# A change to a kernel

A Trainium2 kernel in raw Bass. Each change is traced through the code before it is run; then its result is given, and at the end why.

## The inputs

From the reference program:

~~~python
kernel_name = 'mk_gnn_ffn_d2_gnn_r8_5d7cdc'
~~~

The reference program's inputs, by name, type and shape:

~~~text
x: float32 [1250, 1024]
src: int32 [21250]
dst: int32 [21250]
L0_gnn_W_self0: float32 [1024, 1024]
L0_gnn_W_neigh0: float32 [1024, 1024]
L0_gnn_b0: float32 [1024]
L0_gnn_W_self1: float32 [1024, 1024]
L0_gnn_W_neigh1: float32 [1024, 1024]
L0_gnn_b1: float32 [1024]
L0_ffn_G1_R: float32 [1, 32, 4, 32]
L0_ffn_G2_R: float32 [4, 16, 1, 16]
L0_ffn_G1_I: float32 [1, 32, 4, 32]
L0_ffn_G2_I: float32 [4, 16, 1, 16]
L0_ffn_bias_real: float32 [512]
L0_ffn_bias_imag: float32 [512]
L1_gnn_W: float32 [1024, 1024]
L1_gnn_a: float32 [1, 2048]
L1_ffn_norm_weight: float32 [1024]
L1_ffn_router_weight: float32 [8, 1024]
L1_ffn_gate_up_weight: float32 [8, 704, 1024]
L1_ffn_down_weight: float32 [8, 1024, 352]
L1_ffn_residual_alpha: float32 []
~~~

## The kernel

This version passes the check below. Parts that the changes do not touch are left out, as marked.

~~~python
import numpy as np
import concourse.bass as bass
from concourse import mybir
from contextlib import ExitStack
F32 = mybir.dt.float32
F32R = mybir.dt.float32r
ALU = mybir.AluOpType
ACT = mybir.ActivationFunctionType
AX = mybir.AxisListType
N, P, D = 1250, 125, 1024
T, K, H = N // P, D // 128, D // 2
BASE = 16512
W_BYTES = K * D * 4
DG = D + 2
G_BYTES = -(-T * DG * 4 // 32) * 32
RAW_AT = 0
WH_AT = RAW_AT + W_BYTES
WL_AT = WH_AT + W_BYTES
GH_AT = WL_AT + W_BYTES
GL_AT = GH_AT + G_BYTES
LOCAL_AT = GL_AT + G_BYTES
# ... lines 22 to 27 stand in the diff
    def __call__(self, name, shape, dt=F32):
        size = 2 if dt == mybir.dt.float16 else 4
        for s in shape[1:]:
            size *= s
        t = self.nc.alloc_sbuf_tensor_at(f"{self.name}_{name}", shape, dt, offset=BASE + self.at)
        self.at += -(-size // 32) * 32
        return t
class Consts:
    SLOTS = 4
    def __init__(self, nc):
        place = Map(nc, CONST_AT, "const")
        self.ident = place("ident", [128, 128])
        self.square = place("square", [128, 128], mybir.dt.int32)
        self.power, self.eps = place("power", [P, 1]), place("eps", [P, 1])
        self.dinv = place("dinv", [P, T])
        self.raw = Map(nc, RAW_AT, "const")("raw", [128, self.SLOTS, D])
        self.raw_loaded = [nc.alloc_semaphore(f"const_raw_loaded{i}") for i in range(self.SLOTS)]
    def load_slice(self, eng, w, n):
        slot = n % self.SLOTS
        rows = w[n % K * 128:(n % K + 1) * 128, :]
# ... lines 48 to 50 left out
LANDED = 32
def move_rows(eng, to, rows, landed):
    for part in (slice(0, 112), slice(112, P)):
        eng.dma_start(to[part], rows[part]).then_inc(landed, 16)
def load_counts(eng, counts, counts_by_src, done, t):
    move_rows(eng, counts[:, :, :].bitcast(F32), counts_by_src[bass.ds(t, 1), :, :, :].rearrange("o s k d -> (o s) k d"), done)
class Dense:
    SLOTS = Consts.SLOTS
    UNFOLDED = 3
    def __init__(self, nc, const, ctx, weights, wh, wl, gh, gl, counts, scores):
        self.nc, self.const, self.weights = nc, const, weights
        self.wh, self.wl, self.gh, self.gl, self.scores = wh, wl, gh, gl, scores
        bank = lambda s: ctx.enter_context(nc.psum_tensor(f"dense_{s}", [128, 512], F32))
        self.own = [[bank(f"own{u}{j}") for j in range(2)] for u in range(2)]
        self.agg = [[bank(f"agg{u}{j}") for j in range(2)] for u in range(2)]
        self.turned = [self.agg[0][r][:, 0:4 * P].rearrange("p (k n) -> p k n", n=P) for r in range(2)]
        local = Map(nc, RAW_AT, "dense")
        self.raw, self.raw_loaded = const.raw, const.raw_loaded
        local.at += 4 * D * self.SLOTS
        self.unfold_at = local.at
        self.bias_row = local("bias_row", [P, D])
        self.x_own = local("x_own", [P, D])
        self.mean = [local(f"mean{j}", [P, H]) for j in range(2)]
        self.y = local("y", [P, D])
        assert local.at <= WH_AT, local.at
        local = Map(nc, self.unfold_at, "dense")
        self.att_row = local("att_row", [P, 2, D])
        self.products = [local(f"products{j}", [P, 2, H]) for j in range(2)]
        assert local.at <= WH_AT, local.at
        local = Map(nc, LOCAL_AT, "dense")
        self.counts = [counts, Map(nc, local.at, "dense")("counts", [P, T, P], F32R)]
        self.xt = [local(f"xt{u}", [128, 2, K, P], F32R) for u in range(2)]
        self.x = [local(f"x{u}", [P, D]) for u in range(2)]
        self.ident = const.ident[0:P, 0:P]
        self.power, self.eps, self.dinv = const.power, const.eps, const.dinv
        self.waits = local("waits", [P, 1])
        self.stats = [local(f"stats{u}", [P, 12]) for u in range(2)]
        self.moments = [local(f"moments{u}", [P, 2]) for u in range(2)]
        self.rstd = [local(f"rstd{u}", [P, 1]) for u in range(2)]
        self.score_parts = local("score_parts", [P, 2, 2, 2])
        assert local.at <= HANDED_AT, local.at
        local = Map(nc, GL_AT, "dense_ffn")
        local.at = GL_AT + G_BYTES - 6 * 4 * D
        self.ffn_bias = local("bias_row", [P, D])
        self.biased = [local(f"biased{u}", [P, D]) for u in range(2)]
        self.xn = local("xn", [P, D])
        self.ffn_y = [local(f"y{u}", [P, D]) for u in range(2)]
# ... lines 98 to 100 left out
    def __init__(self, nc, d, name, index, before):
        sem = lambda s: nc.alloc_semaphore(f"{name}_{s}")
        self.d, self.index, self.before = d, index, before
        self.next_unfolded = index + 1 == d.UNFOLDED
        self.high, self.low, self.used = sem("w_high"), sem("w_low"), sem("w_used")
# ... lines 106 to 125 left out
    def __init__(self, nc, d, name, index, before, xt_in, counts_by_src, counts_loaded, bias, residual, out):
        sem = lambda s: nc.alloc_semaphore(f"{name}_{s}")
        self.d, self.before, self.after = d, before, None
        if before is not None:
            before.after = self
        self.xt_in, self.counts_by_src, self.counts_loaded = xt_in, counts_by_src, counts_loaded
        self.bias, self.residual, self.out = bias, residual, out
        self.w = WeightSlices(nc, d, name, index, before.w if before is not None else None)
        self.once = sem("once")
        self.xt_loaded = sem("xt_loaded")
        self.x_loaded = sem("x_loaded")
        self.own_ready = sem("own_ready")
        self.w.last_used = self.own_ready
        self.agg_ready = sem("agg_ready")
        self.mean_scaled = sem("mean_scaled")
        self.x_biased = sem("x_biased")
        self.mean_ready = sem("mean_ready")
        self.y_ready = sem("y_ready")
        self.y_stored = sem("y_stored")
# ... lines 145 to 155 left out
        def loads_of(t, first, side=None):
# ... lines 157 to 276 left out
        def neighbours(t, u, first, pair=None):
# ... lines 278 to 335 left out
class Project:
    def __init__(self, nc, d, name, index, before, rows, result, normalize=False, relu=False, xt_out=None,
                 bias=None, out=None, score_w=None, counts_ahead=None, unfold=None):
        sem = lambda s: nc.alloc_semaphore(f"{name}_{s}")
        self.d, self.before, self.after = d, before, None
        before.after = self
        self.rows, self.result, self.normalize, self.relu = rows, result, normalize, relu
        self.xt_out, self.bias, self.out, self.score_w = xt_out, bias, out, score_w
        self.counts_ahead, self.unfold = counts_ahead, unfold
        self.w = WeightSlices(nc, d, name, index, before.w)
        self.x_loaded = [sem(f"x_loaded{u}") for u in range(2)]
        self.xt_high = sem("xt_high")
        self.xt_low = sem("xt_low")
        if xt_out is not None:
            self.xt_stored = [sem(f"xt_stored{u}") for u in range(2)]
        if normalize:
            self.stats_ready = sem("stats_ready")
            self.moments_ready = sem("moments_ready")
            self.rstd_ready = sem("rstd_ready")
            self.var_eps = sem("var_eps")
            self.xn_ready = sem("xn_ready")
        self.turned_ready = sem("turned_ready")
        self.acc_ready = sem("acc_ready")
        self.w.last_used = self.acc_ready
        if result != "residual":
            self.acc_high = sem("acc_high")
            self.acc_free = sem("acc_free")
        if result != "split":
            self.extra = sem("extra")
        if result == "scores":
            self.scored = sem("scored")
            self.score_ready = sem("score_ready")
        if result == "residual":
            self.biased_ready = sem("biased_ready")
            self.y_ready = sem("y_ready")
            self.y_stored = [sem(f"y_stored{u}") for u in range(2)]
        if unfold is not None:
            self.unfold_zeroed = sem("unfold_zeroed")
            self.trains_loaded = sem("trains_loaded")
            self.unfold_step = sem("unfold_step")
            self.unfold_stored = sem("unfold_stored")
# ... lines 377 to 404 left out
    def sync(self, sp):
        def step(pair, u):
# ... lines 407 to 409 left out
        if isinstance(self.before, Aggregate):
# ... lines 411 to 415 left out
            step(0, 1)
            self.before.out_stored(sp, T - 1)
        else:
            step(0, 0)
# ... lines 420 to 425 stand in the diff
        if isinstance(self.after, Project):
# ... lines 427 to 469 left out
    def unfold_all(self, pool):
        C, B, E = 4, 32, 16
        KT, HB = H // 128, B // 2
        train1, train2, w_out = self.unfold
        local = Map(self.d.nc, self.d.unfold_at, "unfold")
        first = local("first", [128, 2, KT, C, B])
# ... lines 476 to 537 left out
    def scalar(self, act):
# ... lines 539 to 549 left out
        if self.result == "scores":
            for u in range(2):
                act.wait_ge(self.before.y_stored[u], LANDED * (T // 2))
        self.result_high(act, 0, 0)
        with act.Fori(0, T // 2 - 1) as pair:
            for u in range(2):
                self.store_y(act, pair * 2 + u, u)
# ... lines 557 to 562 stand in the diff
        self.result_high(act, T - 1, 1)
        self.store_y(act, T - 1, 1)
    def stats_of(self, dve, t, u, pair):
        d = self.d
        dve.wait_ge(self.x_loaded[u], LANDED * (pair + 1))
# ... lines 568 to 589 left out
    def turn_low(self, dve, t, u):
        d = self.d
        for r in range(2):
            dve.wait_ge(self.xt_high, 2 * t + r + 1)
            low, high = d.xt[u][:, 1, 4 * r:4 * r + 4, :], d.xt[u][:, 0, 4 * r:4 * r + 4, :].bitcast(F32)
# ... lines 595 to 599 left out
    def result_of(self, dve, t, u, pair):
        d = self.d
        for j in range(2):
# ... lines 603 to 609 left out
            else:
# ... lines 611 to 618 left out
                low = d.gl[0:P, bass.ds(t, 1), cols].rearrange("p o n -> p (o n)")
# ... lines 620 to 624 left out
    def vector(self, dve):
# ... lines 626 to 638 left out
        with dve.Fori(0, T // 2 - 1) as pair:
            for u in range(2):
                self.stats_of(dve, pair * 2 + (u + 2), u, pair + 1)
                self.apply(dve, pair * 2 + (u + 2), u)
                self.result_of(dve, pair * 2 + u, u, pair)
# ... lines 644 to 650 stand in the diff
        self.result_of(dve, T - 1, 1, T // 2 - 1)
    def turn(self, pe, t, u, pair):
# ... lines 653 to 655 left out
        else:
            pe.wait_ge(self.x_loaded[u], LANDED * (pair + 1))
# ... lines 658 to 665 left out
    def tensor(self, pe):
# ... lines 667 to 691 left out
        def products_last():
            pe.wait_ge(self.y_ready if self.result == "residual" else self.acc_free, 2 * T - 4)
            pe.wait_ge(self.xt_low, T)
            for k in range(K):
                if k == K // 2 and isinstance(self.after, Project):
                    self.after.turn(pe, 0, 0, 0)
                for j in range(2):
                    ins = slice_of(1, j, k)
                    if k == K - 1:
                        ins.then_inc(self.acc_ready, 1)
# ... lines 702 to 708 left out
        with pe.Fori(1, T // 2 - 1) as pair:
            for u in range(2):
                t = pair * 2 + u
                products(t, u, 0, False)
                self.turn(pe, t + 1, 1 - u, pair + u)
# ... lines 714 to 726 stand in the diff
        self0 = Aggregate(nc, d, "self0", 0, None, xt0, counts_by_src, counts_loaded[0], bias0, None, h0)
        self0.stored_rows, self0.stored_counts = stored_rows, stored_counts
        neigh1 = Project(nc, d, "neigh1", 1, self0, h0, "split", relu=True, xt_out=xt1,
                         counts_ahead=(counts, counts_by_src, counts_loaded[1][0]), unfold=(train1, train2, w_ffn))
# ... lines 731 to 736 stand in the diff
        def _(sp):
            for s in stages:
                s.sync(sp)
        @block.gpsimd
        def _(pool):
            for s in stages:
                s.gpsimd(pool)
        @block.scalar
        def _(act):
            for s in stages:
                s.scalar(act)
        @block.vector
        def _(dve):
            for s in stages:
                s.vector(dve)
        @block.tensor
        def _(pe):
            for s in stages:
                s.tensor(pe)
# ... lines 756 to 760 left out
STEP = 4
# ... lines 762 to 766 left out
WINDOWS = N // WINDOW
WQ = WINDOW * T
WINDOW_SLOT = [0, 1, 0, 1, 2]
def count_project_phase(nc, name, const, edges_dst_chunks, edges_src_cols, edges_dst_cols, first_w, next_w, rows, xt_out,
                        wh, wl, gh, gl, counts_by_src, counts_by_dst, counts_ahead):
    sem = lambda s: nc.alloc_semaphore(f"{name}_{s}")
    W_PARTS = 4
    ROUNDS = [(0, 4), (4, 4), (8, 2)]
    PARTS = {0: [(0, 0, 0, WINDOW)], 1: [(0, WINDOW, 0, WINDOW)], 2: [(0, 2 * WINDOW, 0, WINDOW // 2), (1, 0, WINDOW // 2, WINDOW // 2)],
             3: [(1, WINDOW // 2, 0, WINDOW)], 4: [(1, WINDOW // 2 + WINDOW, 0, WINDOW)]}
    with ExitStack() as ctx:
        ps = lambda s, shape: ctx.enter_context(nc.psum_tensor(f"{name}_{s}", shape, F32))
        local = Map(nc, RAW_AT, name)
        hot_row = local("hot_row", [128, RING, WQ], F16)
        hot_column = local("hot_column", [128, RING, P + 3], F16)
        local.at = max(local.at, RAW_AT + 4 * D * (const.SLOTS + 1))
# ... lines 783 to 785 left out
        base = local("base", [128, WINDOWS])
# ... lines 787 to 799 left out
        local = Map(nc, LOCAL_AT, name)
# ... lines 801 to 806 left out
        local = Map(nc, GH_AT, name)
# ... lines 808 to 824 left out
        first, after, last, packed = (local(s, [WINDOWS, 1]) for s in ("first", "after", "last", "packed"))
        assert local.at <= GH_AT + row_nine, local.at
        w_raw = Map(nc, GL_AT, name)("w_raw", [128, K, D])
        ident = const.ident
        counted = [ps(f"counted{b}", [128, 512]) for b in range(2)]
        acc = [ps(f"acc{j}", [128, 512]) for j in range(2)]
        turned = [ps(f"turned{r}", [128, 4, P]) for r in range(2)]
        count_turned = [ps(f"count_turned{b}", [128, 512]) for b in range(2)]
        made = sem("made")
        const_made = sem("const_made")
        consts = sem("consts")
# ... lines 836 to 855 left out
        acc_ready = sem("acc_ready")
# ... lines 857 to 870 left out
        fixed = lambda t: isinstance(t, int)
# ... lines 872 to 1265 left out
EXPERTS, TOP, HID = 8, 2, 352
BLOCK = 128
BLOCKS = (TOP * N + EXPERTS * (BLOCK - 1) + EXPERTS) // BLOCK
SLOT_BLOCKS = BLOCKS + 3
# ... lines 1270 to 1281 left out
class ExpertBuffers:
    FIRST_SIDE = 1
    def __init__(self, nc):
        place = Map(nc, RAW_AT, "expert")
        self.up_raw = place("up_raw", [128, K, 2 * HID])
        self.low_at = place.at
        place = Map(nc, SIDE_AT, "expert")
        w = place("w", [128, 2, SIDE_N], F32R)
        self.up_w = w[:, :, 0:UP_N].rearrange("p s (a k n) -> p s a k n", a=2, k=K)
        self.down_w = w[:, :, UP_N:SIDE_N].rearrange("p s (a k n) -> p s a k n", a=2, k=HK)
        assert place.at == DOWN_RAW_AT
        self.down_raw = place("down_raw", [128, HK, D])
        self.late_at = place.at
        place = Map(nc, GATHERED_AT, "expert")
        self.x = place("x", [BLOCK, 2, D])
        self.plan = place("plan", [1, PLAN], I32)
        self.index = place("index", [128, SLOT_BLOCKS], I32)
        self.row = place("row", [128, SLOT_BLOCKS], I32)
        self.share = place("share", [128, SLOT_BLOCKS])
        assert place.at <= HANDED_AT, place.at
        self.gathered = nc.alloc_semaphore("expert_gathered")
    def load_up(self, eng, gate_up_t, e, p, done):
        k0, k1 = PIECES[p][0]
        eng.dma_start(self.up_raw[:, k0:k1, :],
                      gate_up_t[bass.ds(e, 1), :, k0 * 2 * HID:k1 * 2 * HID].rearrange("o p (k n) -> (o p) k n", n=2 * HID)).then_inc(done, 16)
    def load_down(self, eng, down_t, e, d, done):
        eng.dma_start(self.down_raw[0:HROWS[d], d, :],
                      down_t[bass.ds(e, 1), d * 128:d * 128 + HROWS[d], :].rearrange("o p n -> (o p) n")).then_inc(done, 16)
    def load_piece(self, eng, gate_up_t, down_t, e, p, done):
        ups, downs = PIECES[p]
        if ups:
            self.load_up(eng, gate_up_t, e, p, done)
        for d in downs:
# ... lines 1315 to 1337 stand in the diff
        low = local("low", [P, D])
        nw_row = local("nw_row", [P, D])
        h = [local(f"h{u}", [P, D]) for u in range(2)]
        scale = local("scale", [P, 1])
# ... lines 1342 to 1348 left out
        before = local("before", [P, T, E])
# ... lines 1350 to 1363 left out
        first = local("first", [P, E + 1])
# ... lines 1365 to 1374 left out
        weight_one = local("weight_one", [P, T])
# ... lines 1376 to 1382 stand in the diff
        filled16 = local("filled16", [P, T * TOP, 2, SLOT_BLOCKS], F16)
        assert local.at <= al_at, local.at
# ... lines 1385 to 1391 stand in the diff
        small = lambda s: [local(f"{s}{u}", [P, 1]) for u in range(2)]
# ... lines 1393 to 1395 left out
        both, base_scale, mean_part, base_bias = small("both"), small("base_scale"), small("mean_part"), small("base_bias")
# ... lines 1397 to 1402 left out
        acc = [[ps(f"acc{u}{b}", [128, 512]) for b in range(3)] for u in range(2)]
        turned_banks = [ps(f"turned{r}", [128, 512]) for r in range(2)]
        turned = [bank[:, 0:4 * P].rearrange("p (k n) -> p k n", n=P) for bank in turned_banks]
        logit_ps = turned_banks[1][0:P, 4 * P:4 * P + EXPERTS]
        place_ps = [acc[0][b] for b in range(2)]
# ... lines 1408 to 1418 stand in the diff
        weight_ready = sem("weight_ready")
        ph_ready = sem("ph_ready")
        pl_ready = sem("pl_ready")
        acc_ready = sem("acc_ready")
# ... lines 1423 to 1461 left out
        def tiles(eng, step):
            for t in range(3):
                step(t, t % 2, t // 2)
            with eng.Fori(0, (T - 6) // 2) as i:
                step(i * 2 + 3, 1, i + 1)
                step(i * 2 + 4, 0, i + 2)
            for t in range(T - 3, T):
                step(t, t % 2, t // 2)
# ... lines 1470 to 1475 stand in the diff
            sp.dma_start(nw_row[:, :], norm_w.broadcast_to([P, D])).then_inc(once, 16)
            sp.dma_start(router[:, :, :], router_t.rearrange("p (k e) -> p k e", e=EXPERTS)).then_inc(once, 16)
            sp.dma_start(scale[:, :], alpha.broadcast_to([P, 1])).then_inc(once, 16)
            def load_counts(t, u):
                move_rows(sp, counts[u][:, :, :], counts_by_dst[bass.ds(t, 1), :, :, :].rearrange("o d k s -> (o d) k s"), counts_loaded[u])
            def load_x(t, u):
                move_rows(sp, x[u][:, :], node_rows(rows, t), x_loaded[u])
            def store_token(t, u):
# ... lines 1484 to 1491 stand in the diff
                    sp.wait_ge(weight_ready, t + 2)
                    load_counts(t + 3, 1 - u)
                if not (fixed(t) and t == 0):
                    finish(t - 1, 1 - u, q + u - 1)
            def finish(t, u, q):
                store_token(t, u)
                sp.wait_ge(base_ready, t + 1)
                move_rows(sp, node_rows(base, t), x[u][:, :], base_stored[u])
# ... lines 1500 to 1507 stand in the diff
            tiles(sp, step)
            sp.wait_ge(acc_ready, 3 * T)
            for d, p in enumerate((2, 3, 3)):
                buffers.load_down(sp, down_t, 0, d, raw_loaded[p])
            finish(T - 1, 1, T // 2 - 1)
            for u in range(2):
                sp.wait_ge(token_stored[u], LANDED * (T // 2))
                sp.wait_ge(base_stored[u], LANDED * (T // 2))
            sp.wait_ge(buffers.gathered, 32)
        @block.gpsimd
        def _(pool):
            pool.iota(square[:, :], pattern=[[1, P]], base=0, channel_multiplier=-1).then_inc(made, 1)
            for tile, value in ((power, -0.5), (eps, 1e-5), (eps_rms, 1e-6), (one, 1.0), (zero, 0.0)):
                pool.memset(tile[:, :], value).then_inc(made, 1)
            for c, sign in enumerate((1.0, -1.0)):
                pool.memset(eps_two[:, c:c + 1], sign * 1e-5).then_inc(made, 1)
# ... lines 1524 to 1534 stand in the diff
                def then(ins):
# ... lines 1536 to 1551 left out
                pool.tensor_tensor(both[u][:, :], rstd[u][:, :], rrms[u][:, :], ALU.mult).then_inc(both_ready, 1)
                then(pool.tensor_tensor(base_scale[u][:, :], rstd[u][:, :], one[:, :], ALU.add))
                then(pool.tensor_tensor(mean_part[u][:, :], mean, rstd[u][:, :], ALU.mult))
                pool.tensor_tensor(base_bias[u][:, :], zero[:, :], mean_part[u][:, :], ALU.subtract).then_inc(bias_ready, 1)
                if fixed(t) and t == T - 3:
                    route_numbers()
            def route_numbers():
                for tile, pattern, start, by_partition in (
                        (expert_i[:, :], [[1, E]], 0, 0), (node_i[:, :], [[P, T]], 0, 1), (steps_i[:, :], [[BLOCK, T]], 0, 0),
                        (ahead_i[:, :, :], [[1, E + 1], [-1, E]], 0, 0), (place_no_i[:, :], [[1, 128]], 0, 0),
                        (block_no_i[:, :], [[1, SLOT_BLOCKS]], 0, 0), (spare_i[:, :], [[0, 1]], N, 1),
                        (less_spare_i[:, :], [[0, 1]], -N, -1), (block_i[:, :, :], [[1, BLOCKS], [0, E]], 0, 0),
# ... lines 1564 to 1571 stand in the diff
            pool.wait_ge(index_made, 1)
            pool.tensor_tensor(zero[:, :], mean_part[0][:, :], mean_part[0][:, :], ALU.subtract)
            for side in range(2):
                pool.indirect_dma_start(buffers.x[:, side, :], None, tokens,
# ... lines 1576 to 1585 stand in the diff
            def edge_high(t, u):
                act.wait_ge(weight_ready, t + 1)
                if not (fixed(t) and t < 2):
                    act.wait_ge(acc_ready, 3 * t - 3)
                act.activation(ph[u][:, :, :], weight[:, :, :], ACT.Copy).then_inc(ph_ready, 1)
# ... lines 1591 to 1604 left out
            def make_base(t, u):
                act.wait_ge(bias_ready, t + 1)
                act.activation(x[u][:, :], x[u][:, :], ACT.Identity, bias=base_bias[u][:, 0:1],
                               scale=base_scale[u][:, 0:1]).then_inc(base_ready, 1)
# ... lines 1609 to 1619 left out
            def step(t, u, q):
# ... lines 1621 to 1630 left out
                if ahead:
                    edge_exp(t + 2)
                evict(t, u, 2)
                act.wait_ge(acc_free, 3 * t + 3)
# ... lines 1635 to 1643 stand in the diff
                if ups:
                    ins = act.activation(buffers.up_w[:, side, 0, slice(*ups), :], buffers.up_raw[:, slice(*ups), :], ACT.Copy)
                for d in downs:
                    ins = act.activation(buffers.down_w[:, side, 0, d, :], buffers.down_raw[:, d, :], ACT.Copy)
                ins.then_inc(w_high, 1)
            def widen(n, rows):
                act.wait_ge(at_ready, n)
                act.activation(at32[:, rows, :], at16[:, rows, :], ACT.Copy).then_inc(at32_ready, 1)
# ... lines 1652 to 1664 left out
            act.activation(ratio[:, :], behind[:, :], ACT.Exp).then_inc(ratio_ready, 1)
            widen(1, slice(0, SETTLED * TOP))
            act.wait_ge(filled_ready, 1)
            act.activation(filled16[:, :, 0, :], filled[:, :, :], ACT.Copy).then_inc(filled16_ready, 1)
            widen(2, slice(SETTLED * TOP, T * TOP))
# ... lines 1670 to 1685 stand in the diff
                dve.wait_ge(ph_ready, t + 1)
                dve.tensor_tensor(pl[u][:, :, :], weight[:, :, :], ph[u][:, :, :].bitcast(F32), ALU.subtract).then_inc(pl_ready, 1)
            def step(t, u, q):
# ... lines 1689 to 1691 left out
                dve.wait_ge(acc_ready, 3 * t + 1)
                dve.tensor_tensor(total[u][:, :], acc[u][2][0:P, width(2):THIRD], eps_two[:, :], ALU.add).then_inc(total_ready, 1)
# ... lines 1694 to 1709 left out
                if not (fixed(t) and t < 2):
                    dve.wait_ge(token_stored[u], LANDED * q)
                    dve.wait_ge(turned_ready, t - 1)
                dve.scalar_tensor_tensor(token[u][:, :], x[u][:, :], moments[u][:, 0:1], nw_row[:, :],
                                         ALU.subtract, ALU.mult).then_inc(centred_ready, 1)
                if ahead:
# ... lines 1716 to 1725 stand in the diff
                ins.then_inc(route_step, 1)
                if wait:
# ... lines 1728 to 1746 left out
            def chosen(t0, t1):
# ... lines 1748 to 1753 left out
                S = [P, (t1 - t0) * TOP, E]
# ... lines 1755 to 1760 left out
            def rank_in_expert(t0, t1, ps):
                some = slice(t0 * TOP, t1 * TOP)
                nt = t1 - t0
                S = [P, nt, TOP, E]
# ... lines 1765 to 1768 left out
                S = [P, nt * TOP, T - 1]
# ... lines 1770 to 1773 left out
                S = [P, nt * TOP, 128]
# ... lines 1775 to 1802 left out
            S = [P, E, T]
# ... lines 1804 to 1806 left out
            S = [P, E + 1, E]
# ... lines 1808 to 1811 left out
            S = [P, T * TOP, E]
# ... lines 1813 to 1816 left out
            S = [P, T * TOP, SLOT_BLOCKS]
# ... lines 1818 to 1836 left out
            dve.tensor_tensor(filled_share[:, :, :], filled[:, :, :],
                              shares[:, :, :].rearrange("p t j -> p (t j)").unsqueeze(2).broadcast_to(S), ALU.mult).then_inc(filled_share_ready, 1)
# ... lines 1839 to 1841 left out
            then(dve.tensor_copy(buffers.row[:, 1:], row_f[:, 1:]), False)
            for p in range(len(PIECES)):
                low_half(p)
            dve.wait_ge(shared, 1)
# ... lines 1846 to 1868 stand in the diff
                ins.then_inc(acc_ready, 1)
            def turn(t, u):
                pe.wait_ge(token_ready, t + 1)
# ... lines 1872 to 1878 stand in the diff
                for k in range(K):
                    ins = pe.matmul(logit_ps, token_t[:, k, :], router[:, k, :], start=k == 0, stop=k == K - 1)
# ... lines 1881 to 1886 stand in the diff
                third(t, u, 2)
                if not (fixed(t) and t < 2):
                    route(t - 2)
            tiles(pe, step)
            def ranks(t0, t1, ps):
                n = (t1 - t0) * E
                rows = lambda tile: tile[:, t0:t1, :].rearrange("p t e -> p (t e)")
                pe.matmul(ps[0:P, 0:n], below[:, :], rows(picked), start=True, stop=False)
                pe.matmul(ps[0:P, 0:n], ones[:, :], rows(before), start=False, stop=True).then_inc(placed, 1)
# ... lines 1896 to 1919 left out
def expert_phase(nc, name, const, buffers, tokens, gate_up_t, down_t, out):
    sem = lambda s: nc.alloc_semaphore(f"{name}_{s}")
    E, KU, W2 = EXPERTS, K, 2 * HID
    with ExitStack() as ctx:
        ps = lambda s, shape: ctx.enter_context(nc.psum_tensor(f"{name}_{s}", shape, F32))
        up_w, down_w, up_raw, down_raw, plan = buffers.up_w, buffers.down_w, buffers.up_raw, buffers.down_raw, buffers.plan
        index, x, ident = buffers.index, buffers.x, const.ident
        local = Map(nc, buffers.low_at, name)
# ... lines 1928 to 1930 left out
        local = Map(nc, buffers.late_at, name)
# ... lines 1932 to 1942 left out
        turned = [ps(f"turned{r}", [128, 4, BLOCK]) for r in range(2)]
        ht_ps = ps("ht_ps", [128, HK, BLOCK])
        made = sem("made")
# ... lines 1946 to 1964 left out
        row_ready = sem("row_ready")
# ... lines 1966 to 2121 left out
        def _(pe):
# ... lines 2123 to 2134 left out
            def up(i):
# ... lines 2136 to 2140 left out
                for out, c0, done in ((gate_ps, 0, gate_done), (up_ps, HID, up_done)):
                    for k in range(K):
                        high, low = (up_w[:, bass.ds(side, 1), part, k, c0:c0 + HID].rearrange("p o n -> p (o n)") for part in range(2))
# ... lines 2144 to 2147 left out
            def down(i):
# ... lines 2149 to 2151 left out
                for j in range(2):
                    for k in range(HK):
                        high, low = (down_w[:, bass.ds(side, 1), part, k, j * H:(j + 1) * H].rearrange("p o n -> p (o n)") for part in range(2))
# ... lines 2155 to 2173 left out
def gnn_ffn_gnn_moe_kernel(nc, x, edges_src_cols, edges_dst_cols, edges_dst_chunks, w_self0, w_neigh0, bias0,
                           w_self1, w_neigh1, bias1, train1, train2, ffn_bias, att_w, att_a, norm_w, router_t,
                           gate_up_t, down_t, alpha, out):
    dram = lambda name, shape, dt=F32: nc.dram_tensor(name, shape, dt, kind="Internal").ap()
    counts_by_src = dram("counts_by_src", [T, P, T, P])
    counts_by_dst = dram("counts_by_dst", [T, P, T, P])
    w_ffn = dram("w_ffn", [D, D])
    xt0 = dram("xt0", [T, 128, 2, K, P])
    xt1 = dram("xt1", [T, 128, 2, K, P])
    h0 = dram("h0", [N, D])
    x1 = dram("x1", [N, D])
    x2 = dram("x2", [N, D])
    tokens = dram("tokens", [N, D])
    place = lambda name, shape, dt, at: nc.alloc_sbuf_tensor_at(name, shape, dt, offset=BASE + at)
    wh = place("wh", [128, K, D], F32R, WH_AT)
    wl = place("wl", [128, K, D], F32R, WL_AT)
    gh = place("gh", [128, T, DG], F32R, GH_AT)
    gl = place("gl", [128, T, DG], F32R, GL_AT)
# ... lines 2192 to 2197 stand in the diff
    before = nc.snapshot_sems()
    const = Consts(nc)
# ... lines 2200 to 2211 stand in the diff
          "w_self1", "w_neigh1", "bias1", "train1", "train2", "ffn_bias", "att_w", "att_a", "norm_w", "router_t",
          "gate_up_t", "down_t", "alpha"]
def _layout(inputs):
# ... lines 2215 to 2222 left out
    return dict(
# ... lines 2224 to 2230 left out
        router_t=a["L1_ffn_router_weight"].reshape(EXPERTS, K, 128).transpose(2, 1, 0).reshape(128, K * EXPERTS),
        gate_up_t=a["L1_ffn_gate_up_weight"].reshape(EXPERTS, 2 * HID, K, 128).transpose(0, 3, 2, 1).reshape(EXPERTS, 128, K * 2 * HID),
        down_t=a["L1_ffn_down_weight"].transpose(0, 2, 1),
        alpha=a["L1_ffn_residual_alpha"].reshape(1, 1))
# ... lines 2235 to 2249 left out
~~~

## The check

Each version is built for the chip and then run in the instruction-level simulator with its race detector on. The run must end, and the outputs must be finite and agree with the reference within bounds. A version can fail by a data race, a semaphore race, a deadlock, NaN or inf, wrong values, a read of memory that it has not written, or a refusal by the build. The simulator fills memory that was never written with NaN and refuses most reads of bytes that still belong to an earlier tile. The race detector takes semaphore waits and drains, with what follows from them, as order. Queue order serves between TensorE's matmuls and transposes, except in the row-tile case below; on another engine it does not order a compute instruction's write after an earlier compute instruction's read, whatever the distance. It also counts as data races, when nothing orders them, two engines on one PSUM bank and 32-partition quadrant, reads included; two matmuls from different row tiles of one tiling mode into one bank and quadrant; and two Pool instructions in which different Q7 cores both read or both write the same 16 partitions, the cores being counted from each operand's start partition. A wait on an engine's compute instruction covers its earlier compute instructions. Most reads of SBUF or PSUM bytes last written under another tensor's name are refused, padding included.

## Change 1, to the kernel above

~~~diff
--- before.py
+++ after.py
@@ -22,6 +22,28 @@
 SBUF_END = 229344
 CONST_AT = SBUF_END - BASE - 1152
 HANDED_AT = CONST_AT - 5024
+EDGE_BYTES = -(-T * P * 4 // 32) * 32
+FIRST_ROWS_AT = HANDED_AT + 96
+FIRST_K = T - 2
+LARGEST = 3.4028234e38
+class FirstEdges:
+    def __init__(self, nc):
+        local = Map(nc, RAW_AT, "first")
+        self.counts = local("counts", [P, T, P])
+        self.ph = local("ph", [P, T, P], F32R)
+        self.in_place = Map(nc, local.at, "first")("values", [P, T, P])
+        self.pl = local("pl", [P, T, P], F32R)
+        self.at = local.at
+        assert local.at <= RAW_AT + 4 * D * Consts.SLOTS
+        self.rows = Map(nc, FIRST_ROWS_AT, "first")("rows", [P, 2, P])
+        sem = lambda s: nc.alloc_semaphore(f"first_{s}")
+        self.counts_loaded = sem("counts_loaded")
+        self.rows_made = sem("rows_made")
+        self.leaky_ready, self.e_ready = sem("leaky_ready"), sem("e_ready")
+        self.weight_ready, self.ph_ready = sem("weight_ready"), sem("ph_ready")
+        self.step = sem("step")
+    def values(self, ks):
+        return self.in_place[:, ks, :]
 class Map:
     def __init__(self, nc, at, name):
         self.nc, self.at, self.name = nc, at, name
@@ -420,6 +442,10 @@
             step(0, 1)
         if self.counts_ahead is not None:
             load_counts(sp, *self.counts_ahead, 0)
+        if self.result == "scores":
+            sp.wait_ge(self.w.low, K)
+            move_rows(sp, self.first_edges.counts[:, :, :], self.counts_by_dst[0:1, :, :, :].rearrange("o d k s -> (o d) k s"),
+                      self.first_edges.counts_loaded)
         with sp.Fori(1, T // 2 - 1) as pair:
             for u in range(2):
                 step(pair, u)
@@ -557,6 +583,14 @@
                 self.turn_high(act, pair * 2 + (u + 2), u, pair + 1)
                 self.result_high(act, pair * 2 + (u + 1), 1 - u)
         self.store_y(act, T - 2, 0)
+        if self.result == "scores":
+            first, ks = self.first_edges, slice(0, FIRST_K)
+            act.wait_ge(first.rows_made, 1)
+            act.activation(first.rows[:, :, :], d.agg[1][0][0:P, 0:2 * P].rearrange("p (t n) -> p t n", n=P), ACT.Copy)
+            act.wait_ge(first.leaky_ready, 1)
+            act.activation(first.values(ks), first.values(ks), ACT.Exp, scale=-1.0).then_inc(first.e_ready, 1)
+            act.wait_ge(first.weight_ready, 1)
+            act.activation(first.ph[:, ks, :], first.values(ks), ACT.Copy).then_inc(first.ph_ready, 1)
         if self.after is None:
             self.scalar_tail(act)
     def scalar_tail(self, act):
@@ -644,7 +678,21 @@
                 self.turn_low(dve, pair * 2 + (u + 2), u)
         if isinstance(self.after, Project):
             self.after.prepare_first(dve)
+        if self.result == "scores":
+            first, ks, S = self.first_edges, slice(0, FIRST_K), [P, FIRST_K, P]
+            dve.wait_ge(first.rows_made, 1)
+            dve.wait_ge(self.score_ready, FIRST_K)
+            dve.tensor_tensor(first.values(ks), self.d.agg[1][0][0:P, 0:P].unsqueeze(1).broadcast_to(S),
+                              self.d.scores[:, ks, 1:2].broadcast_to(S), ALU.add).then_inc(first.step, 1)
+            dve.wait_ge(first.step, 1)
+            dve.scalar_tensor_tensor(first.values(ks), first.values(ks), 0.1, first.values(ks), ALU.mult, ALU.max).then_inc(first.leaky_ready, 1)
         self.result_of(dve, T - 2, 0, T // 2 - 1)
+        if self.result == "scores":
+            dve.wait_ge(first.counts_loaded, LANDED)
+            dve.wait_ge(first.e_ready, 1)
+            dve.scalar_tensor_tensor(first.values(ks), first.values(ks), LARGEST, first.counts[:, ks, :], ALU.min, ALU.mult).then_inc(first.weight_ready, 1)
+            dve.wait_ge(first.ph_ready, 1)
+            dve.tensor_tensor(first.pl[:, ks, :], first.values(ks), first.ph[:, ks, :].bitcast(F32), ALU.subtract).then_inc(first.step, 1)
         if self.after is None:
             self.vector_tail(dve)
     def vector_tail(self, dve):
@@ -714,13 +762,18 @@
                 products(t, u, 1, False)
         products(T - 2, 0, 0, False)
         self.turn(pe, T - 1, 1, T // 2 - 1)
+        if self.result == "scores":
+            pe.wait_ge(self.score_ready, 2)
+            for t in range(2):
+                ins = pe.matmul(d.agg[1][0][0:P, t * P:(t + 1) * P], d.scores[:, t, 0:1].broadcast_to([P, P]), d.ident, start=True, stop=True)
+            ins.then_inc(self.first_edges.rows_made, 1)
         products(T - 2, 0, 1, False)
         if self.after is not None:
             products_last()
         else:
             products(T - 1, 1, 0, False)
             products(T - 1, 1, 1, False)
-def dense_phase(nc, const, wh, wl, gh, gl, counts, scores, counts_loaded, xt0, xt1, counts_by_src, stored_rows, stored_counts, x, h0, x1, x2,
+def dense_phase(nc, const, first_edges, counts_by_dst, wh, wl, gh, gl, counts, scores, counts_loaded, xt0, xt1, counts_by_src, stored_rows, stored_counts, x, h0, x1, x2,
                 w_self0, w_neigh1, w_self1, w_ffn, att_w, bias0, bias1, train1, train2, ffn_bias, att_a):
     with ExitStack() as ctx:
         d = Dense(nc, const, ctx, [w_self0, w_neigh1, w_self1, w_ffn, att_w], wh, wl, gh, gl, counts, scores)
@@ -731,6 +784,7 @@
         self1 = Aggregate(nc, d, "self1", 2, neigh1, xt1, counts_by_src, counts_loaded[1], bias1, x, x1)
         ffn = Project(nc, d, "ffn", 3, self1, x1, "residual", normalize=True, bias=ffn_bias, out=x2)
         att_h = Project(nc, d, "att_h", 4, ffn, x2, "scores", normalize=True, score_w=att_a)
+        att_h.first_edges, att_h.counts_by_dst = first_edges, counts_by_dst
         stages = (self0, neigh1, self1, ffn, att_h)
         block = ctx.enter_context(nc.Block())
         @block.sync
@@ -1315,23 +1369,23 @@
             self.load_down(eng, down_t, e, d, done)
 PIECES = [((0, 3), ()), ((3, 6), ()), ((6, 8), (0,)), (None, (1, 2))]
 PIECE_LOADS = [1, 1, 2, 2]
-def attention_phase(nc, name, const, buffers, rows, counts_by_dst, scores, norm_w, router_t, gh, gl, base, tokens, alpha, gate_up_t, down_t):
+def attention_phase(nc, name, const, first_edges, buffers, rows, counts_by_dst, scores, norm_w, router_t, gh, gl, base, tokens, alpha, gate_up_t, down_t):
     sem = lambda s: nc.alloc_semaphore(f"{name}_{s}")
     E = EXPERTS
-    LARGEST = 3.4028234e38
     THIRD = DG // 3
     BANKS = [2, 0, 1]
     width = lambda b: THIRD if b < 2 else D - 2 * THIRD
     with ExitStack() as ctx:
         ps = lambda s, shape: ctx.enter_context(nc.psum_tensor(f"{name}_{s}", shape, F32))
-        local = Map(nc, RAW_AT, name)
-        counts = [local(f"counts{u}", [P, T, P]) for u in range(2)]
-        z = [local(f"z{u}", [P, T, P]) for u in range(2)]
+        local = Map(nc, first_edges.at, name)
+        counts = [first_edges.counts, local("counts1", [P, T, P])]
+        z0 = local("z0", [P, T, P])
+        map_at = local.at
+        z = [z0, local("z1", [P, T, P])]
         e = local("e", [P, T, P])
         weight = local("weight", [P, T, P])
-        ph_at = local.at
-        ph = [local(f"ph{u}", [P, T, P], F32R) for u in range(2)]
-        pl = [local(f"pl{u}", [P, T, P], F32R) for u in range(2)]
+        ph = [first_edges.ph, local("ph1", [P, T, P], F32R)]
+        pl = [first_edges.pl, local("pl1", [P, T, P], F32R)]
         al_at = local.at
         al_row = local("al_row", [P, T, P])
         x = [local(f"x{u}", [P, D]) for u in range(2)]
@@ -1376,7 +1430,8 @@
         shares = local("shares", [P, T, TOP])
         row_f = local("row_f", [128, SLOT_BLOCKS])
         assert local.at <= GH_AT, local.at
-        local = Map(nc, ph_at, f"{name}_map")
+        assert map_at >= RAW_AT + 4 * K * 2 * HID
+        local = Map(nc, map_at, f"{name}_map")
         at32 = local("at32", [P, T * TOP, 128])
         filled = local("filled", [P, T * TOP, SLOT_BLOCKS])
         filled_share = local("filled_share", [P, T * TOP, SLOT_BLOCKS])
@@ -1385,7 +1440,7 @@
         local = Map(nc, LOCAL_AT, name)
         token = [local(f"token{u}", [P, D]) for u in range(2)]
         token_t = local("token_t", [128, K, P])
-        ident = local("ident", [P, P])
+        ident = const.ident[0:P, 0:P]
         square = local("square", [P, P], mybir.dt.int32)
         router = local("router", [128, K, EXPERTS])
         sc = scores
@@ -1408,11 +1463,11 @@
         count_ps, index_ps, share_ps = acc[0][2], acc[1][0], acc[1][1]
         once = sem("once")
         made = sem("made")
-        consts = sem("consts")
         row_ready = sem("row_ready")
         al_ready = sem("al_ready")
         counts_loaded = [sem(f"counts_loaded{u}") for u in range(2)]
         x_loaded = [sem(f"x_loaded{u}") for u in range(2)]
+        late_z = sem("late_z")
         z_ready = sem("z_ready")
         leaky_ready = sem("leaky_ready")
         e_ready = sem("e_ready")
@@ -1470,6 +1525,7 @@
         fixed = lambda t: isinstance(t, int)
         side = buffers.FIRST_SIDE
         SETTLED = T - 2
+        LATE = slice(FIRST_K, T)
         block = ctx.enter_context(nc.Block())
         @block.sync
         def _(sp):
@@ -1484,8 +1540,9 @@
                 sp.wait_ge(token_ready, t + 1)
                 move_rows(sp, node_rows(tokens, t), token[u][:, :], token_stored[u])
             def step(t, u, q):
-                if fixed(t) and t == T - 2:
+                if fixed(t) and t == T - 1:
                     sp.wait_ge(weight_ready, T)
+                    sp.wait_ge(acc_ready, 3 * T - 3)
                     for p in range(3):
                         buffers.load_up(sp, gate_up_t, 0, p, raw_loaded[p])
                 if not fixed(t) or t + 3 < T:
@@ -1500,8 +1557,8 @@
                 if not fixed(t) or t + 2 < T:
                     sp.wait_ge(base_stored[u], LANDED * q + LANDED)
                     load_x(t + 2, u)
+            load_counts(1, 1)
             for t in range(2):
-                load_counts(t, t)
                 load_x(t, t)
             sp.wait_ge(weight_ready, 1)
             load_counts(2, 0)
@@ -1524,11 +1581,11 @@
                 pool.memset(gh[0:P, :, D + c:D + c + 1].bitcast(F32), sign).then_inc(made, 1)
             pool.memset(gl[0:P, :, D:DG].bitcast(F32), 0.0).then_inc(made, 1)
             pool.wait_ge(made, 11)
-            pool.wait_ge(al_ready, 3)
             def edge_z(t, u):
                 if not (fixed(t) and t < 2):
                     pool.wait_ge(leaky_ready, t - 1)
-                pool.tensor_tensor(z[u][:, :, :], al_row[:, bass.ds(t, 1), :].broadcast_to([P, T, P]),
+                rows = first_edges.rows[:, 1:2, :] if fixed(t) and t == 1 else al_row[:, bass.ds(t, 1), :]
+                pool.tensor_tensor(z[u][:, :, :], rows.broadcast_to([P, T, P]),
                                    sc[:, :, 1:2].broadcast_to([P, T, P]), ALU.add).then_inc(z_ready, 1)
             def step(t, u, q):
                 done = [0]
@@ -1564,8 +1621,9 @@
                         (sign_i[:, :, :], [[0, E // 2], [-2, 2]], 1, 0)):
                     pool.iota(tile, pattern=pattern, base=start, channel_multiplier=by_partition).then_inc(route_made, 1)
                 pool.memset(ones[:, :], 1.0).then_inc(route_made, 1)
-            for t in range(3):
-                edge_z(t, t % 2)
+            edge_z(1, 1)
+            pool.wait_ge(al_ready, 2)
+            edge_z(2, 0)
             tiles(pool, step)
             for u in range(2):
                 pool.wait_ge(token_stored[u], LANDED * (T // 2))
@@ -1576,10 +1634,6 @@
                                         bass.IndirectOffsetOnAxis(buffers.index[:, side:side + 1], 0)).then_inc(buffers.gathered, 16)
         @block.scalar
         def _(act):
-            act.wait_ge(row_ready, 1)
-            for r, (k0, kn) in enumerate([(0, 4), (4, 4), (8, 2)]):
-                act.activation(al_row[:, k0:k0 + kn, :],
-                               acc[r // 2][r % 2][0:P, 0:kn * P].rearrange("p (k n) -> p k n", n=P), ACT.Copy).then_inc(al_ready, 1)
             def edge_exp(t):
                 act.wait_ge(leaky_ready, t + 1)
                 act.activation(e[:, :, :], e[:, :, :], ACT.Exp, scale=-1.0).then_inc(e_ready, 1)
@@ -1635,9 +1689,16 @@
                 act.activation(low[:, :], low[:, :], ACT.Exp, scale=-1.0).then_inc(exp_ready, 1)
                 if ahead:
                     edge_high(t + 2, u)
-            for t in range(2):
-                edge_exp(t)
-                edge_high(t, t)
+            act.wait_ge(leaky_ready, 1)
+            act.activation(first_edges.values(LATE), first_edges.values(LATE), ACT.Exp, scale=-1.0).then_inc(e_ready, 1)
+            act.wait_ge(weight_ready, 1)
+            act.activation(ph[0][:, LATE, :], first_edges.values(LATE), ACT.Copy).then_inc(ph_ready, 1)
+            act.wait_ge(row_ready, 1)
+            for r in range(2):
+                act.activation(al_row[:, 2 + 4 * r:6 + 4 * r, :],
+                               acc[1][r][0:P, 0:4 * P].rearrange("p (k n) -> p k n", n=P), ACT.Copy).then_inc(al_ready, 1)
+            edge_exp(1)
+            edge_high(1, 1)
             def high_half(p):
                 ups, downs = PIECES[p]
                 act.wait_ge(raw_loaded[p], 16 * PIECE_LOADS[p])
@@ -1670,16 +1731,13 @@
             high_half(3)
         @block.vector
         def _(dve):
-            dve.wait_ge(made, 1)
-            dve.tensor_scalar(ident[:, :], square[:, :], 0.0, None, ALU.is_equal).then_inc(consts, 1)
-            dve.wait_ge(made, 11)
             def edge_leaky(t, u):
-                dve.wait_ge(z_ready, t + 1)
+                dve.wait_ge(z_ready, t)
                 dve.wait_ge(weight_ready, t)
                 dve.scalar_tensor_tensor(e[:, :, :], z[u][:, :, :], 0.1, z[u][:, :, :], ALU.mult, ALU.max).then_inc(leaky_ready, 1)
             def edge_weight(t, u, q):
                 dve.wait_ge(e_ready, t + 1)
-                dve.wait_ge(counts_loaded[u], LANDED * q + LANDED)
+                dve.wait_ge(counts_loaded[u], LANDED * q + LANDED * u)
                 dve.wait_ge(pl_ready, t)
                 dve.scalar_tensor_tensor(weight[:, :, :], e[:, :, :], LARGEST, counts[u][:, :, :], ALU.min, ALU.mult).then_inc(weight_ready, 1)
             def edge_low(t, u):
@@ -1716,10 +1774,19 @@
                     edge_low(t + 2, u)
                 if fixed(t) and t == T - 2:
                     route_setup()
-            for t in range(2):
-                edge_leaky(t, t)
-                edge_weight(t, t, 0)
-                edge_low(t, t)
+            S = [P, T - FIRST_K, P]
+            late = first_edges.values(LATE)
+            dve.tensor_tensor(late, first_edges.rows[:, 0:1, :].broadcast_to(S), sc[:, LATE, 1:2].broadcast_to(S), ALU.add).then_inc(late_z, 1)
+            dve.wait_ge(late_z, 1)
+            dve.scalar_tensor_tensor(late, late, 0.1, late, ALU.mult, ALU.max).then_inc(leaky_ready, 1)
+            dve.wait_ge(e_ready, 1)
+            dve.scalar_tensor_tensor(late, late, LARGEST, counts[0][:, LATE, :], ALU.min, ALU.mult).then_inc(weight_ready, 1)
+            dve.wait_ge(ph_ready, 1)
+            dve.tensor_tensor(pl[0][:, LATE, :], late, ph[0][:, LATE, :].bitcast(F32), ALU.subtract).then_inc(pl_ready, 1)
+            edge_leaky(1, 1)
+            edge_weight(1, 1, 0)
+            edge_low(1, 1)
+            dve.wait_ge(made, 11)
             n = [0]
             def then(ins, wait=True):
                 n[0] += 1
@@ -1846,23 +1913,25 @@
             then(dve.tensor_copy(buffers.share[:, 1:], share_ps[:, 0:last]), False)
         @block.tensor
         def _(pe):
-            pe.wait_ge(consts, 1)
-            for t in range(T):
-                r = t // 4
-                ins = pe.matmul(acc[r // 2][r % 2][0:P, (t % 4) * P:(t % 4 + 1) * P],
-                                sc[:, t, 0:1].broadcast_to([P, P]), ident[:, :], start=True, stop=True)
-            ins.then_inc(row_ready, 1)
-            pe.wait_ge(al_ready, 3)
             pe.wait_ge(made, 11)
+            def score_rows():
+                for t in range(2, T):
+                    r, k = (t - 2) // 4, (t - 2) % 4
+                    ins = pe.matmul(acc[1][r][0:P, k * P:(k + 1) * P], sc[:, t, 0:1].broadcast_to([P, P]), ident, start=True, stop=True)
+                ins.then_inc(row_ready, 1)
             def third(t, u, n):
-                if n == 0:
+                if n == 0 and not (fixed(t) and t == 0):
                     pe.wait_ge(pl_ready, t + 1)
+                if n == 0 and fixed(t) and t == 1:
+                    pe.wait_ge(al_ready, 2)
                 if not (fixed(t) and t < 2):
                     pe.wait_ge(acc_free, 3 * t + n - 5)
                 b = BANKS[n]
                 cols = slice(b * THIRD, (b + 1) * THIRD)
                 out = acc[u][b][0:P, 0:THIRD]
                 for k in range(T):
+                    if fixed(t) and t == 0 and n == 0 and k == FIRST_K:
+                        pe.wait_ge(pl_ready, 1)
                     pe.matmul(out, ph[u][:, k, :], gh[0:P, k, cols], start=k == 0, stop=False)
                     pe.matmul(out, ph[u][:, k, :], gl[0:P, k, cols], start=False, stop=False)
                     ins = pe.matmul(out, pl[u][:, k, :], gh[0:P, k, cols], start=False, stop=k == T - 1)
@@ -1872,7 +1941,7 @@
                 pe.wait_ge(token_t_ready, t)
                 pe.wait_ge(logit_read, t)
                 for k in range(K):
-                    ins = pe.transpose(turned[k // 4][:, k % 4, :], token[u][:, k * 128:(k + 1) * 128], ident[:, :])
+                    ins = pe.transpose(turned[k // 4][:, k % 4, :], token[u][:, k * 128:(k + 1) * 128], ident)
                 ins.then_inc(turned_ready, 1)
             def route(t):
                 pe.wait_ge(token_t_ready, t + 1)
@@ -1881,6 +1950,8 @@
                 ins.then_inc(logit_ready, 1)
             def step(t, u, q):
                 third(t, u, 0)
+                if fixed(t) and t == 0:
+                    score_rows()
                 if not (fixed(t) and t < 2):
                     turn(t - 2, u)
                 third(t, u, 1)
@@ -2192,6 +2263,7 @@
     counts = place("counts", [P, T, P], F32R, HANDED_AT)
     scores = place("scores", [P, T, 2], F32, HANDED_AT)
     counts_loaded = [[nc.alloc_semaphore(f"counts_loaded{i}{u}") for u in range(2)] for i in range(2)]
+    first_edges = FirstEdges(nc)
     def clear_semaphores(before):
         nc.clear_and_free_semaphores(nc.allocated_since(before))
         nc.all_engine_barrier()
@@ -2200,12 +2272,12 @@
     stored_rows, stored_counts = count_project_phase(
         nc, "neigh0", const, edges_dst_chunks, edges_src_cols, edges_dst_cols, w_neigh0, w_self0, x, xt0, wh, wl, gh, gl,
         counts_by_src, counts_by_dst, (counts, counts_by_src, counts_loaded[0][0]))
-    dense_phase(nc, const, wh, wl, gh, gl, counts, scores, counts_loaded, xt0, xt1, counts_by_src, stored_rows, stored_counts, x, h0, x1, x2,
+    dense_phase(nc, const, first_edges, counts_by_dst, wh, wl, gh, gl, counts, scores, counts_loaded, xt0, xt1, counts_by_src, stored_rows, stored_counts, x, h0, x1, x2,
                 w_self0, w_neigh1, w_self1, w_ffn, att_w, bias0, bias1, train1, train2, ffn_bias, att_a)
     clear_semaphores(before)
     experts = ExpertBuffers(nc)
     before = nc.snapshot_sems()
-    attention_phase(nc, "att", const, experts, x2, counts_by_dst, scores, norm_w, router_t, gh, gl, out, tokens, alpha, gate_up_t, down_t)
+    attention_phase(nc, "att", const, first_edges, experts, x2, counts_by_dst, scores, norm_w, router_t, gh, gl, out, tokens, alpha, gate_up_t, down_t)
     clear_semaphores(before)
     expert_phase(nc, "experts", const, experts, tokens, gate_up_t, down_t, out)
 _NAMES = ["x", "edges_src_cols", "edges_dst_cols", "edges_dst_chunks", "w_self0", "w_neigh0", "bias0",
~~~

### Trace

1. Hunks in order.
 - FirstEdges: SBUF counts at 0, ph at 5024, values and pl both at 10048, end 15072; rows at HANDED_AT+96; seven semaphores.
 - Project.sync: loads counts_by_dst[0] after `w.low`.
 - Project.scalar: copies agg[1][0] into rows, then Exp, then ph.
 - Project.vector: add from agg[1][0], leaky, weight, pl for k 0..7.
 - Project.tensor: two matmuls into agg[1][0], `rows_made`.
 - Signatures and the att_h attributes.
 - attention_phase layout: counts1, z0, map_at, z1, e, weight, ph1, pl1.
 - ident comes from const; `consts` removed; `late_z` and LATE added.
 - SP: up_raw load at T-1 behind acc_ready; tile 0 counts load removed.
 - Pool: edge_z starts at t=1.
 - ACT, DVE: tile 0 only for k 8..9.
 - PE: score_rows after the first third.
 - Top level: FirstEdges built and passed.

2. Space. Each [P,T,P] tile takes 5000 bytes, padded to 5024. Three give 15072, under the asserted 16384. Attention: counts1 15072, z0 20096, map_at 25120, z1 25120, e 30144, weight 35168, ph1 40192, pl1 45216, al_at 50240. The assert needs 25120 >= 4*8*704 = 22528, which holds. al_at is where it was, and the map starts 5024 bytes earlier, so its end assert gets easier. Rows end at HANDED_AT+1096; scores end at +80. The handed counts tile shares those bytes, but it serves the aggregates, which end before att_h's scores.

3. Raw area. May values be written while weights are still read from raw? The counts DMA waits `sp.wait_ge(self.w.low, K)`. The DVE add waits score_ready 8, and tiles 0..7 need PE products over all slices of att_w, so both halves are split by then. att_row begins at 16384, beyond 15072. The add is ordered.

4. Names. values and pl share bytes. k 0..7 are written as values, read as values, then written as pl after `ph_ready`; k 8..9 follow the same course in attention. PE reads only pl, and `late` never reads k below 8. No read crosses names.

5. New matmuls on PE. Stationary is scores[:, t, 0:1] broadcast, moving is const ident [P,P], both fp32, outputs at columns 0..124 and 125..249 of one bank, each start=True and stop=True. Nothing accumulates over a cleared bit. PE waits score_ready 2. Project's transposes use agg[0]; the lines naming its accumulator banks are left out.

6. Readers of agg[1][0]. DVE: `dve.wait_ge(first.rows_made, 1)`, `dve.wait_ge(self.score_ready, FIRST_K)`, then tensor_tensor with `self.d.agg[1][0][0:P, 0:P]` as input. ACT: `act.wait_ge(first.rows_made, 1)`, then an activation reading `d.agg[1][0][0:P, 0:2 * P]`. Both touch all four quadrants of one bank. The Trainium skill's PSUM page says that ScalarE-read against VectorE-read in one bank and quadrant collides, even at disjoint columns. Does anything order the pair?

7. DVE first, then ACT: ACT's wait that covers the add is `act.wait_ge(first.leaky_ready, 1)`, and it stands after the copy. Before the copy come result_high of tile 8 (last trip: pair 3, u 1) and store_y(T-2). result_high(8) needs PE's acc_ready for tile 8; PE reaches that through products(8), and neither those matmuls nor the printed `rows_made` matmuls wait for the new add. turn_low(8) and result_of(7) precede the add on DVE, so waits on them do not cover it.

8. ACT first, then DVE: the copy carries no then_inc. The next ACT increment, `e_ready`, already requires leaky_ready, which comes after the add. score_ready 8 concerns tile 7, before the copy. Neither direction is closed by a printed line. store_y's body is left out: its y_ready and y_stored semaphores exist only for "residual", which suggests no wait here for "scores". If it did wait for result_of(T-2), that would order the add first.

9. Dense chain for deadlock. ACT waits weight_ready; DVE gets there after result_of(8), which needs result_high(8), already issued by ACT. DVE then waits ph_ready, which ACT gives. `first.step` reaches 2, and its only wait is for 1, before the second increment. The chain ends.

10. counts_by_dst in DRAM is now read inside dense. Its stores and their waits are left out, so their order cannot be settled.

11. Attention start. DVE late: late_z 1, leaky_ready 1; ACT e_ready 1; weight_ready 1; ACT ph_ready 1; DVE pl_ready 1. PE third(0,0,0) runs k 0..7, then waits pl_ready 1. score_rows follows, row_ready 1, ACT copies al_row 2..5 and 6..9, al_ready 2. Pool edge_z(1) gives z_ready 1, and edge_leaky(1) waits z_ready 1. Tile 2: edge_z waits al_ready 2 and leaky_ready 1, giving z_ready 2. Tile 9 needs z_ready 9, and edge_z(9) gives that. There is no cycle.

12. Counts. Slot 0's first load in this phase is t=2, and edge_weight(2,0,q=1) waits LANDED*1. Slot 1: t=1 waits LANDED, t=3 waits 2*LANDED. `load_counts(2, 0)` waits weight_ready 1, after the late read of counts0. The values match the loads.

13. PSUM in attention. score_rows writes acc[1][0] and acc[1][1]; tile 1's third waits al_ready 2 before PE reuses them, so ACT's copies are done. Tile 0 uses acc[0].

14. Removed waits. `consts` went with the private ident; the const one is older. DVE's made 11 moves after its tile 1 operations, none of which reads those tiles; PE keeps made 11 before using gh's extra columns.

15. up_raw takes 0..22527: counts0, ph0, pl0, counts1 and part of z0. weight_ready 10 covers counts and z0; acc_ready 27 covers PE's reads of ph0 and pl0 for tile 8. PE's tile 8 does not need SP's finish(8), so SP does not wait in a ring. The shifted map covers z1, e and weight; the ACT widening waits at_ready from DVE after those reads.

16. Weighing: attention's counting closes. The riskiest access is the pair of reads of agg[1][0]: both start from the same `rows_made`, and no printed line orders one after the other. Unless the unseen store_y does so, the race detector should report ACT and DVE on one PSUM bank. The forecast is a data race.

Verdict before the run: it fails with a data race (chance of passing: 34 in 100).

### Result

The version failed with a data race.

~~~text
PsumBankConflict: PSUM bank conflict (core 0): Activation READ(dense_agg10) and the earlier DVE READ(dense_agg10) both use PSUM bank 6, partitions 0-31, and nothing orders them: the earlier instruction is DVE instruction #930 and engine Activation is only synchronized with DVE instructions through #916.
Prior Instruction I-6551 : DVE TensorTensor wait:S[att_h_score_ready]>=8 out=[dt.float32@first_values_57_set:[[1250, 125], [1, 1000]]] in=[dt.float32@dense_agg10_set:[[512, 125], [0, 8], [1, 125]], dt.float32@scores_54_set+1:[[20, 125], [2, 8], [0, 125]]] op=AluOpType.add  update:S[first_step]++1
Current Instruction I-5949 : ACT Activation wait:S[first_rows_made]>=1 out=[dt.float32@first_rows_59_set:[[250, 125], [1, 250]]] in=[dt.float32@dense_agg10_set:[[512, 125], [1, 250]], 0, 1, 0] func=ActivationFunctionType.Copy 
~~~

## Trying a fix

Steps 6 to 8 found this: I-6551, the DVE add, is #930, while Activation's copy I-5949 is synchronized with DVE only through #916. The copy must follow the add; the `leaky_ready` wait that ACT already has supplies that order once it precedes the copy.

~~~diff
--- before.py
+++ after.py
@@ -587,6 +587,6 @@
             first, ks = self.first_edges, slice(0, FIRST_K)
             act.wait_ge(first.rows_made, 1)
+            act.wait_ge(first.leaky_ready, 1)
             act.activation(first.rows[:, :, :], d.agg[1][0][0:P, 0:2 * P].rearrange("p (t n) -> p t n", n=P), ACT.Copy)
-            act.wait_ge(first.leaky_ready, 1)
             act.activation(first.values(ks), first.values(ks), ACT.Exp, scale=-1.0).then_inc(first.e_ready, 1)
             act.wait_ge(first.weight_ready, 1)
~~~

`leaky_ready` is raised after DVE has waited for its add, so the copy's bank read comes later. No ring arises: DVE reaches `leaky_ready` without this copy, and ACT needed the same wait for Exp. No count or space changes. The remaining risk is a hidden second fault, in the order of the counts_by_dst load behind left-out stores or in the shifted attention map; the printed waits there appear sufficient. Chance of passing: 83 in 100.

The patched version passed the check.

The pass confirms that ordering the copy behind `leaky_ready` removes the reported conflict; the patched version was not run on a chip. The patch cures the fault; it also holds the copy behind the leaky step, which the order of the two reads does not need. "The copy must follow the add" is too strong: an increment on the copy, with a DVE wait on it before the add, would also order the two reads. "The printed waits there appear sufficient" says too much: the waits behind the `counts_by_dst` stores and the lines that raise `at_ready` and `filled_ready` are left out, so for those orders the try rested on lines that are not shown.

## Why change 1 failed

The rule comes from the check's text, with which the Trainium skill's PSUM page agrees: two engines on one PSUM bank and 32-partition quadrant need an order between them, reads included. Before the change ACT alone read the score rows out of PSUM; Pool formed the sums from `al_row` in SBUF.

A chip would be harmed when the reads overlap: that page measured ScalarE-read against VectorE-read as raising `PSUM_COLLISION`, with mostly wrong data. Whether the two reads of this kernel overlap on a chip was not measured.

The trace in hindsight. The forecast was right, by the real cause. Step 6 set up the pair and steps 7 and 8 decided it. Step 15 lists too little under the shifted map: `filled16` runs from 40160 to 42560, past weight's end at 40192 and into ph1, which PE reads for tile 9, and the step does not check that order. The recounted numbers hold: 15072 under 16384, 25120 against 22528, al_at 50240, result_high of tile 8 in the last trip, acc_ready 27.

Step 8 leaned on the left-out store_y; the message settles that nothing in it ordered the reads. Step 10 left the order of the `counts_by_dst` stores open; the patched version, which keeps that load, shows no race in the simulator. Its pass also agrees with the conclusions of steps 9 and 11 to 15, though it settles nothing about a chip.

To carry over. When a change lets two engines use one PSUM bank and 32-partition quadrant, reads included, look for waits that order one access after the other, directly or through another engine. Waiting on the same writer does not order two readers, and reads that overlap there collide.
